# A change to a kernel

A Trainium2 kernel in raw Bass. Each change is traced through the code before it is run; then its result is given, and at the end why.

## The inputs

From the reference program:

~~~python
kernel_name = 'mk_hybrid_d1_jaxref_r8_f5af06'
~~~

The reference program's inputs, by name, type and shape:

~~~text
L0_attn_a_x: float32 [8, 512, 128]
L0_attn_a_norm_w: float32 [128]
L0_attn_a_Wq: float32 [128, 128]
L0_attn_a_Wk: float32 [128, 128]
L0_attn_a_Wv: float32 [128, 128]
L0_attn_a_Wqf: float32 [8, 16]
L0_attn_a_Wkf: float32 [8, 16]
L0_attn_a_Wout: float32 [256, 128]
L0_attn_b_xk: float32 [4, 128, 128]
L0_attn_b_xv: float32 [4, 128, 128]
L0_attn_b_time_decay: float32 [128, 1]
L0_attn_b_time_first: float32 [128, 1]
L0_attn_b_time_mix_k: float32 [1, 1, 128]
L0_attn_b_time_mix_v: float32 [1, 1, 128]
L0_attn_b_time_mix_r: float32 [1, 1, 128]
L0_attn_b_Wk: float32 [128, 128]
L0_attn_b_Wv: float32 [128, 128]
L0_attn_b_Wr: float32 [128, 128]
L0_attn_b_Wo: float32 [128, 128]
L0_ffn_router_w: float32 [128, 8]
L0_ffn_router_b: float32 [8]
L0_ffn_w1: float32 [8, 128, 1024]
L0_ffn_w2: float32 [8, 512, 128]
~~~

## The kernel

This version passes the check below. Parts that the changes do not touch are left out, as marked.

~~~python
import concourse.bass as bass
from concourse import mybir
from contextlib import ExitStack
F32 = mybir.dt.float32
BF16 = mybir.dt.bfloat16
I32 = mybir.dt.int32
U32 = mybir.dt.uint32
ALU = mybir.AluOpType
ACT = mybir.ActivationFunctionType
AX = mybir.AxisListType
P = 128
B = 8
T = 512
TPB = T // P
NT = B * TPB
H = 16
HD = P // H
FEAT = 16
WIN = 64
NW = T // WIN
NP = H // 2
PARTS = 3
ROWS = 6 * HD
HALF = 64
NEG = -1.0e30
SLOTSC = 3
E = 8
FFN = 512
KF = FFN // P
# ... lines 30 to 37 left out
class Chain:
    def __init__(self, engine, sem):
        self.engine, self.sem, self.base, self.n = engine, sem, 0, 0
    def at(self, base):
        self.base, self.n = base, 0
    def link(self, ins):
        self.n += 1
        ins.then_inc(self.sem, 1)
        self.engine.wait_ge(self.sem, self.base + self.n)
# ... lines 47 to 56 left out
def build(nc, x_in, norm_w, Wq, Wk, Wv, Wqf, Wkf, Wout, xk_in, xv_in, time_decay, time_first,
# ... lines 58 to 62 left out
    with ExitStack() as ctx:
        def sb(name, shape, dt=F32):
            return ctx.enter_context(nc.sbuf_tensor(name, shape, dt))
        X = sb("X", [P, NT, P])
        ident = sb("ident", [P, P])
        identb = sb("identb", [P, P], BF16)
# ... lines 69 to 91 left out
LOADED = 16 * 4
# ... lines 93 to 98 left out
        before, after, ahead = b > 0, b + 1 < B, b + 2 < B
# ... lines 100 to 123 left out
def build_attention(nc, x_tiles, norm_w, Wq, Wk, Wv, Wqf, Wkf, Wout, X, ident, identb, mv, rstd, stats, half):
    LIN = [[(0, 0)], [(1, 0)], [(2, 0), (3, 2 * P)]]
    NL = 4 * len(LIN)
    NU = NL + 4
    RP = 4
    LAG = 3
    SUM = 16
    GROUPS = [(0, 4), (4, 8), (8, 16), (16, 24), (24, 32)]
# ... lines 132 to 138 stand in the diff
        def sem(name):
            return ctx.enter_context(nc.semaphore(name))
        def both(name):
            return [sem(name + "_even"), sem(name + "_odd")]
        sc = ctx.enter_context(nc.psum_tensor("scores", [P, SLOTSC, 1024], F32))
        acc = ctx.enter_context(nc.psum_tensor("acc", [P, 2, T], F32))
        qs = [sb(f"qs{u}", [P, NP, T], BF16) for u in range(2)]
        ks = [sb(f"ks{u}", [P, WIN + NP * T], BF16) for u in range(2)]
        k2s = [sb(f"k2s{u}", [P, NP, T], BF16) for u in range(2)]
        maskq = sb("maskq", [P, NW, P], BF16)
        vpad = [sb(f"vpad{u}", [P, NW, H, 32]) for u in range(2)]
        prob = sb("prob", [P, RP, 2, 1024])
        parts = sb("parts", [P, 2, 3, PARTS, T], BF16)
# ... lines 152 to 158 stand in the diff
        den, rden = sb("den", [P, TPB * H]), sb("rden", [P, TPB * H])
        ytok = sb("ytok", [P, 2, TPB, P])
        yT = sb("yT", [P, 2, T])
        wo = sb("wo", [P, 2, P])
        wq, wk, wv = sb("wq", [P, P]), sb("wk", [P, P]), sb("wv", [P, P])
        nw = sb("nw", [P, 1])
        wqfT, wkfT = sb("wqfT", [FEAT, HD]), sb("wkfT", [FEAT, HD])
        qrep, krep = sb("qrep", [FEAT, HD, H]), sb("krep", [FEAT, HD, H])
        wqp, wkp = sb("wqp", [P, P]), sb("wkp", [P, P])
        wkpT, wk2 = sb("wkpT", [P, P]), sb("wk2", [P, P])
        same = sb("same", [P, H])
# ... lines 170 to 172 left out
        x_in_s, w_in_s, wo_s = [sem(f"x_loaded{g}") for g in range(len(GROUPS))], sem("w_loaded"), sem("wout_loaded")
        const_s, pads_s, vpad_s, maskq_s = sem("consts"), sem("pads_ready"), both("vpad_zeroed"), sem("maskq_ready")
        pch, vch = sem("pool_steps"), sem("dve_steps")
        stat_s, scale_s, resid_s = sem("stats_done"), sem("scales_done"), sem("residual_ready")
        weights_s, feat_s, wkpT_s, wk2_s = sem("weights_ready_q"), sem("feat_done"), sem("wkpT_ready"), sem("wk2_ready")
        feat_ps, wkpT_ps, wk2_ps = sem("feat_psum"), sem("wkpT_psum"), sem("wk2_psum")
        hn_s, hnT_s, hT_s = sem("hn_ready"), sem("hnT_psum"), sem("hT_ready")
# ... lines 180 to 186 stand in the diff
        mjob, tjob, ujob, njob, bjob, ojob = (sem(n) for n in (
            "max_scores", "negmax_transposed", "unit_scores", "sums_transposed", "y_transposed", "out_ready"))
        maxed, split_s, exped, normed, backed, added = (sem(n) for n in (
            "max_done", "negmax_split", "weights_ready", "normalised", "yT_ready", "out_added"))
        pv_s, copied = sem("unit_summed"), sem("sums_copied")
        pe_go, sp_go = sem("pe_goes"), sem("sp_goes")
        block = ctx.enter_context(nc.Block())
        def unit_no(b, n):
            return b * NU + n
        def scores_read(b, n, a):
# ... lines 197 to 204 stand in the diff
            def store(b, n, part):
                u = b % 2
                for m, (kp, qp) in enumerate(PRODUCTS):
                    if (qp if n == 0 else kp) == part:
                        sp.dma_start(parts_dram[n, b, m], parts[:, u, n, part]).then_inc(stored[u], 16)
            def store_qk(b):
# ... lines 211 to 214 left out
                for n in range(2):
                    for part in range(1, PARTS):
                        store(b, n, part)
            def store_k2(b):
                sp.wait_ge(k21_s, b + 1)
                store(b, 2, 0)
# ... lines 221 to 249 stand in the diff
            sp.dma_start(nw[:], norm_w.rearrange("(p a) -> p a", a=1)).then_inc(w_in_s, 16)
            with nc.allow_non_contiguous_dma("128 numbers"):
                sp.dma_start(wqfT[:], Wqf.rearrange("d f -> f d")).then_inc(w_in_s, 16)
                sp.dma_start(wkfT[:], Wkf.rearrange("d f -> f d")).then_inc(w_in_s, 16)
            for g in range(1, len(GROUPS)):
                load_x(g)
            for y in range(2):
                for g in range(4):
# ... lines 258 to 271 stand in the diff
                    store_qk(b + 2)
                    store_k2(b + 2)
                    sp.wait_ge(stored[b % 2], SPLIT * (b // 2 + 2))
                    sp.wait_ge(exped, scores_read(b, NL - 1, 1))
                    load_k2(b + 2)
                    sp.wait_ge(exped, scores_read(b, NU - 1, 1))
                    load_qk(b + 2)
        @block.gpsimd
        def _(pool):
            ch = Chain(pool, pch)
            def scales(g):
                part = slice(*GROUPS[g])
                pool.wait_ge(stat_s, g + 1)
                ch.link(nc.gpsimd.tensor_scalar(t1[:, part], mv[:, part, 1], EPS_LN, None, ALU.add))
                ch.link(nc.gpsimd.tensor_tensor(rstd[:, part], t1[:, part], half[:, part], ALU.pow))
                ch.link(nc.gpsimd.tensor_tensor(t1[:, part], rstd[:, part], rstd[:, part], ALU.mult))
                ch.link(nc.gpsimd.tensor_tensor(t1[:, part], t1[:, part], mv[:, part, 1], ALU.mult))
                ch.link(nc.gpsimd.tensor_scalar(t1[:, part], t1[:, part], EPS_RMS, None, ALU.add))
                ch.link(nc.gpsimd.tensor_tensor(r2[:, part], t1[:, part], half[:, part], ALU.pow))
                nc.gpsimd.tensor_tensor(hs[:, part], rstd[:, part], r2[:, part], ALU.mult).then_inc(scale_s, 1)
# ... lines 292 to 296 left out
            for d in range(HD):
                ch.link(nc.gpsimd.affine_select(out=same[:], in_=same[:], compare_op=ALU.not_equal, fill=0.5,
                                                base=-H * d, pattern=[[-1, H]], channel_multiplier=1))
            ch.link(nc.gpsimd.tensor_copy(identb[:], ident[:]))
# ... lines 301 to 306 stand in the diff
                ch.link(nc.gpsimd.affine_select(out=m, in_=m, compare_op=ALU.is_ge, fill=NEG, base=0,
                                                pattern=[[0, NW], [1, P]], channel_multiplier=-1))
                ch.link(nc.gpsimd.affine_select(out=m, in_=m, compare_op=ALU.is_ge, fill=NEG, base=WIN,
                                                pattern=[[0, NW], [-1, P]], channel_multiplier=1))
            nc.gpsimd.memset(maskq[:, 0, 0:WIN], NEG).then_inc(maskq_s, 1)
            ch.link(nc.gpsimd.memset(vpad[1][:], 0.0))
# ... lines 313 to 324 stand in the diff
                        m = prob[:, n % RP, a, :].rearrange("p (h n) -> p h n", h=2)[:, :, col:col + P]
                        sel = nc.gpsimd.affine_select(out=m, in_=m, compare_op=ALU.is_ge, fill=0.0, base=0,
                                                      pattern=[[0, 2], [1, P]], channel_multiplier=-1)
                    sel.then_inc(masked_s, 1)
                if (kind, n, a) == ("unit", NL, 0):
                    pool.wait_ge(hn_s, b + 1)
                    for t in range(b * TPB, b * TPB + TPB):
                        r = nc.gpsimd.tensor_scalar(X[:, t, :], X[:, t, :], gain[:, t:t + 1], shift[:, t:t + 1],
# ... lines 333 to 335 left out
        def _(act):
            for kind, b, n, a, slot in jobs:
                u = b % 2
                ps = sc[:, slot, :]
                if kind == "kweight":
                    act.wait_ge(wkpT_ps, 1)
                    nc.scalar.activation(wkpT[:], ps[:, 0:P], ACT.Copy).then_inc(wkpT_s, 1)
                if kind == "k2weight":
                    act.wait_ge(wk2_ps, 1)
                    nc.scalar.activation(wk2[:], ps[:, 0:P], ACT.Copy).then_inc(wk2_s, 1)
                if kind == "turn":
# ... lines 347 to 349 left out
                    nc.scalar.activation(hT[:, u, WIN:], ps[:, 0:T], ACT.Copy).then_inc(hT_s, 1)
                if kind == "qk":
# ... lines 352 to 354 left out
                    nc.scalar.activation(parts[:, u, 0:2, 0, :], ps.rearrange("p (n t) -> p n t", n=2), ACT.Copy)\
                        .then_inc(qk1_s, 1)
                if kind == "k2":
                    act.wait_ge(k2_s, b + 1)
                    nc.scalar.activation(parts[:, u, 2, 0, :], ps[:, 0:T], ACT.Copy).then_inc(k21_s, 1)
                if kind == "v":
                    act.wait_ge(v_s, b + 1)
                    act.wait_ge(vpad_s[u], 2)
# ... lines 363 to 371 stand in the diff
                if kind == "unit":
                    act.wait_ge(ujob, scores_read(b, n, a))
                    if unit_no(b, n) >= RP:
                        act.wait_ge(pv_s, unit_no(b, n) - RP + 1)
                    if n < NL:
                        w = max(col + (TPB - kc) * P for kc, col in LIN[n % len(LIN)])
                        nc.scalar.activation(prob[:, n % RP, a, :].rearrange("p (h n) -> p h n", h=2)[:, :, 0:w],
                                             ps.rearrange("p (h n) -> p h n", h=2)[:, :, 0:w],
# ... lines 380 to 384 left out
        def _(dve):
            V = nc.vector
            ch = Chain(dve, vch)
            def statistics(g):
                lo, hi = GROUPS[g]
# ... lines 390 to 396 left out
            def tokens_in(b):
                dve.wait_ge(scale_s, group_of[b] + 1)
                if b >= 2:
                    dve.wait_ge(hnT_s, b - 1)
                for t in range(TPB):
                    k = b * TPB + t
                    h = V.tensor_scalar(hn[:, b % 2, t, :], X[:, k, :], mv[:, k, 0:1], hs[:, k:k + 1], ALU.subtract,
                                        ALU.mult)
                h.then_inc(hn_s, 1)
            def copy_sums(b, c):
                last = (NL // 2 - 1, NL - 1, NL + 1, NU - 1)[c]
                dve.wait_ge(pv_s, unit_no(b, last) + 1)
                V.tensor_copy(sums_sb[:, c // 2, c % 2, :], acc[:, c % 2, :]).then_inc(copied, 1)
            copy_at = {}
            for b in range(B):
# ... lines 412 to 421 stand in the diff
                V.tensor_scalar(dst[:].rearrange("p (d h) -> p h d", h=H), w[:].rearrange("p (h d) -> p h d", d=HD),
                                nw[:], None, ALU.mult)
            V.tensor_scalar(wv[:], wv[:], nw[:], None, ALU.mult)
            V.tensor_copy(qrep[:], wqfT[:].unsqueeze(2).broadcast_to([FEAT, HD, H]))
# ... lines 426 to 433 stand in the diff
                if kind == "feat":
                    dve.wait_ge(const_s, 1)
# ... lines 436 to 441 stand in the diff
                    ch.link(V.tensor_tensor(rem[:, 0:2], src, parts[:, u, 0:2, 0, :], ALU.subtract))
                    V.sem_inc(qkrem_s, 1)
# ... lines 444 to 446 left out
                if kind == "k2":
                    dve.wait_ge(k21_s, b + 1)
                    ch.link(V.tensor_tensor(rem[:, 2], ps[:, 0:T], parts[:, u, 2, 0, :], ALU.subtract))
                    V.sem_inc(k2rem_s, 1)
                    ch.link(V.tensor_copy(parts[:, u, 2, 1, :], rem[:, 2]))
                    V.tensor_tensor(parts[:, u, 2, 2, :], rem[:, 2], parts[:, u, 2, 1, :], ALU.subtract)\
# ... lines 453 to 460 stand in the diff
                    dve.wait_ge(tjob, b + 1)
                    tr = ps[0:NP * NW, 0:P]
                    ch.link(V.tensor_copy(nm[:, u, 0, :], tr))
                    ch.link(V.tensor_tensor(nr[:], tr, nm[:, u, 0, :], ALU.subtract))
                    ch.link(V.tensor_copy(nm[:, u, 1, :], nr[:]))
                    V.tensor_tensor(nm[:, u, 2, :], nr[:], nm[:, u, 1, :], ALU.subtract).then_inc(split_s, 1)
                if kind == "norm":
# ... lines 468 to 471 left out
                    V.tensor_tensor(ytok[:, n].rearrange("p t (h d) -> p (t h) d", d=HD), s[:, :, 0:HD],
                                    rden[:].unsqueeze(2).broadcast_to([P, TPB * H, HD]), ALU.mult).then_inc(normed, 1)
                if kind == "out":
                    dve.wait_ge(ojob, b + 1)
                    dve.wait_ge(resid_s, b + 1)
                    x = X[:, b * TPB:b * TPB + TPB, :].rearrange("p t d -> p (t d)")
# ... lines 478 to 484 stand in the diff
                        copy_sums(*copy_at[unit_no(b, n)])
                    if n == NU - 2 and b + 3 < B:
                        tokens_in(b + 3)
                    if (b, n) == (B - 1, NU - 1):
                        copy_sums(B - 1, 2)
                        copy_sums(B - 1, 3)
        @block.tensor
        def _(pe):
            free = [None] * SLOTSC
            def take(slot, reader, value):
                if free[slot]:
                    pe.wait_ge(*free[slot])
                    pe.sem_inc(pe_go, 1)
                free[slot] = (reader, value)
            def half_of(hh):
                return slice(HALF * hh, HALF * hh + HALF)
            def lin_scores(u, j, part, a, slot):
                p = j + 4 * a
                for kc, col in LIN[part]:
                    for hh in range(2):
                        rows = slice(HALF * hh, HALF * hh + ROWS)
                        at = T * hh + col
                        mm = nc.tensor.matmul(sc[:, slot, at:at + T - P * kc], k2s[u][rows, p, P * kc:P * kc + P],
                                              qs[u][rows, p, P * kc:], start=True, stop=True)
                return mm
            def win_scores(u, j, a, slot):
                p = j + 4 * a
                for f, n in ((0, 1), (1, NW - 1)):
                    for hh in range(2):
                        eye = identb[half_of(hh), half_of(hh)].unsqueeze(1).broadcast_to([HALF, n, WIN])
                        nc.tensor.matmul(sc[:, slot, T * hh + WIN * f:T * hh + WIN * (f + n)], maskq[half_of(hh), f, :], eye,
                                         start=f == 0, stop=False, skip_group_check=True)
                for w in range(NW):
                    for hh in range(2):
                        rows = slice(HALF * hh, HALF * hh + ROWS + PARTS)
                        at = T * hh + WIN * w
                        mm = nc.tensor.matmul(sc[:, slot, at:at + WIN], ks[u][rows, T * p + WIN * w:T * p + WIN * w + P],
                                              qs[u][rows, p, WIN * w:WIN * w + WIN], start=False, stop=True,
# ... lines 523 to 539 stand in the diff
                    j, todo = n // len(LIN), [(2 * kc + 1, P * kc, T - P * kc, [T * hh + col for hh in range(2)])
                                              for kc, col in LIN[n % len(LIN)]]
                    opens = n % len(LIN) == 0 and j % 2 == 0
                else:
                    j, todo = n - NL, [(w, WIN * w, WIN, [T * hh + WIN * w for hh in range(2)]) for w in range(NW)]
                    opens = j % 2 == 0
                for x, (w, col, width, at) in enumerate(todo):
                    for a in range(2):
                        for hh in range(2):
                            g = a + 2 * hh
                            mm = nc.tensor.matmul(acc[32 * g:32 * g + 32, j // 2, col:col + width],
                                                  vpad[u][:, w, 4 * g + j, :], prob[:, n % RP, a, at[hh]:at[hh] + width],
                                                  start=opens and x == 0, stop=True, skip_group_check=True)
                return mm
            def unit_sums(b, n):
                if n == 0:
                    pe.wait_ge(vready, 2 * b + 2)
# ... lines 557 to 562 stand in the diff
                    pe.wait_ge(exped, scores_read(b, n, 1))
                sums(b % 2, n).then_inc(pv_s, 1)
            for kind, b, n, a, slot in jobs:
                u = b % 2
                if kind == "feat":
# ... lines 568 to 571 left out
                if kind == "kweight":
                    take(slot, wkpT_s, 1)
                    pe.wait_ge(const_s, 1)
                    nc.tensor.transpose(sc[:, slot, 0:P], wkp[:], ident[:]).then_inc(wkpT_ps, 1)
                if kind == "k2weight":
# ... lines 577 to 579 left out
                    nc.tensor.matmul(sc[:, slot, 0:P], wkpT[:], feat[:], start=True, stop=True).then_inc(wk2_ps, 1)
# ... lines 581 to 586 left out
                if kind == "qk":
                    take(slot, qkrem_s, b + 1)
                    pe.wait_ge(hT_s, b + 1)
                    for x, w in enumerate((wqp, wkp)):
                        mm = nc.tensor.matmul(sc[:, slot, T * x:T * x + T], w[:], hT[:, u, WIN:], start=True, stop=True)
                    mm.then_inc(qk_s, 1)
                if kind == "k2":
                    take(slot, k2rem_s, b + 1)
                    if b == 0:
                        pe.wait_ge(wk2_s, 1)
# ... lines 597 to 604 stand in the diff
                    if a == 0 and n == 0:
                        pe.wait_ge(qk_loaded[u], LOADED * (b // 2 + 1))
                        pe.sem_inc(pe_go, 1)
# ... lines 608 to 614 stand in the diff
                    take(slot, exped, scores_read(b, n, a))
                    if n < NL:
                        lin_scores(u, n // len(LIN), n % len(LIN), a, slot).then_inc(ujob, 1)
                    else:
                        win_scores(u, n - NL, a, slot).then_inc(ujob, 1)
# ... lines 620 to 624 left out
                if kind == "max":
                    take(slot, maxed, b * NP + n + 1)
                    if n == 0:
                        pe.wait_ge(qk_loaded[u], LOADED * (b // 2 + 1))
                        pe.sem_inc(pe_go, 1)
                        pe.wait_ge(maskq_s, 1)
                        pe.sem_inc(pe_go, 1)
                    max_scores(u, n, slot).then_inc(mjob, 1)
# ... lines 633 to 639 stand in the diff
                    pe.wait_ge(copied, 4 * b + 2 * n + 2)
                    for t in range(TPB):
                        for y in range(2):
                            tr = nc.tensor.transpose(sc[:, slot, P * (2 * t + y):P * (2 * t + y) + P],
                                                     sums_sb[:, n, y, P * t:P * t + P], ident[:])
                    tr.then_inc(njob, 1)
                if kind == "back":
# ... lines 647 to 653 left out
                if kind == "out":
                    take(slot, added, b + 1)
                    if b == 0:
                        pe.wait_ge(wo_s, 8 * 16)
                        pe.sem_inc(pe_go, 1)
                    pe.wait_ge(backed, b + 1)
                    for t in range(TPB):
                        for k in range(2):
                            mm = nc.tensor.matmul(sc[:, slot, P * t:P * t + P], yT[:, k, P * t:P * t + P], wo[:, k, :],
                                                  start=k == 0, stop=k == 1)
                    mm.then_inc(ojob, 1)
def normalise_tokens(nc, dve, ch, X, xn, stats, mv, rstd, stat_s, scale_s, xn_s, ready=None):
    for q in range(LN + 1):
        if q < LN:
            if ready:
                ready(q)
            part_stats(nc, ch, X, stats, mv, q).then_inc(stat_s, 1)
# ... lines 671 to 682 left out
def build_route(nc, name, X, xn, ident, mv, rstd, stats, half, router_w, router_b, tokens, expert,
                pmax, xn_dram, weights):
    with ExitStack() as ctx:
        def sb(n, shape, dt=F32):
            return ctx.enter_context(nc.sbuf_tensor(f"{name}_{n}", shape, dt))
        def sem(n):
            return ctx.enter_context(nc.semaphore(f"{name}_{n}"))
        trp = ctx.enter_context(nc.psum_tensor(f"{name}_trp", [P, 2, T], F32))
        logit_ps = ctx.enter_context(nc.psum_tensor(f"{name}_logit_ps", [P, NT, E], F32))
        cnt_ps = ctx.enter_context(nc.psum_tensor(f"{name}_cnt_ps", [P, 2, 512], F32))
        token_ps = ctx.enter_context(nc.psum_tensor(f"{name}_token_ps", [P, 3, SLOTS], F32))
# ... lines 694 to 700 left out
        before, oneb = sb("before", [P, P], BF16), sb("oneb", [P, P], BF16)
        ones = sb("ones", [P, E * NT])
        tot, cum, place = (sb(n, [P, E, NT]) for n in ("tot", "cum", "place"))
        count, tiles, end, off = (sb(n, [P, E]) for n in ("count", "tiles", "end", "off"))
# ... lines 705 to 716 left out
        r_in, w_in, stat_s, scale_s, xn_s, tr_s, xT_s, logit_s = (sem(n) for n in (
            "router_loaded", "weights_loaded", "stats_done", "scales_done", "xn_ready", "xn_transposed", "xT_ready",
            "logits_ready"))
        tile_s, lane_s, token_s, pmax_s, xn_out = (sem(n) for n in (
            "tiles_marked", "lanes_marked", "tokens_psum", "pmax_ready", "tokens_stored"))
        const_s, pch, vch, shift_s, exp_s, hot_s, cnt_s = (sem(n) for n in (
# ... lines 723 to 761 left out
        def _(act):
            for b in range(B):
# ... lines 764 to 766 left out
                nc.scalar.activation(xT[:, b % 2, :], trp[:, b % 2, :], ACT.Copy).then_inc(xT_s, 1)
# ... lines 768 to 771 left out
            nc.scalar.activation(intile[:, :, 1, :], intile[:, :, 2, :], ACT.Copy, scale=part[:]).then_inc(lane_s, 1)
        @block.tensor
        def _(pe):
            pe.wait_ge(r_in, 32)
            for b in range(B + 1):
# ... lines 777 to 783 left out
                if b:
                    pe.wait_ge(xT_s, b)
                    for t in range(TPB):
                        mm = nc.tensor.matmul(logit_ps[:, TPB * (b - 1) + t, :], xT[:, (b - 1) % 2, P * t:P * t + P],
                                              rw[:], start=True, stop=True)
                    mm.then_inc(logit_s, 1)
# ... lines 790 to 796 left out
            for t in range(NT):
                if t % TPB == 0:
                    pe.wait_ge(tile_s, 3 + t // TPB)
                mm = nc.tensor.matmul(token_ps[:].rearrange("p a s -> p (a s)"), atlane[:, t, :],
                                      intile[:, t, :, :].rearrange("p a s -> p (a s)"), start=t == 0, stop=t == NT - 1)
            mm.then_inc(token_s, 1)
        @block.vector
        def _(dve):
# ... lines 805 to 807 left out
            dve.wait_ge(logit_s, B)
# ... lines 809 to 869 left out
def build_experts(nc, name, ident, w1s, w2s, expert, tokens, xn_dram, y_dram):
    R = 8
    Q = 4
    AHEAD = 4
    with ExitStack() as ctx:
        def sb(n, shape, dt=F32):
            return ctx.enter_context(nc.sbuf_tensor(f"{name}_{n}", shape, dt))
        sems = []
        def sem(n):
            sems.append(nc.alloc_semaphore(f"{name}_{n}"))
            return sems[-1]
# ... lines 881 to 885 left out
        y_ps = ctx.enter_context(nc.psum_tensor(f"{name}_y_ps", [P, 2, 512], F32))
# ... lines 887 to 889 left out
        loaded = [sem(f"tile_loaded{u}") for u in range(R)]
        stored = [sem(f"tile_stored{u}") for u in range(R)]
        tr_s, xT_s, a_s, g_s, silu_s, hg_s, hgtr_s, hgT_s, y_s, yo_s, pch, pe_go, pool_go = (sem(n) for n in (
# ... lines 893 to 905 left out
        def has(s, lo, hi=SLOTS):
            return not isinstance(s, int) or lo <= s < hi
        @block.gpsimd
        def _(pool):
            ch = Chain(pool, pch)
            def load(s, u):
                ch.link(nc.gpsimd.tensor_copy(index[:, u:u + 1, :], tokens[:, bass.ds(s, 1), :]))
                pool.sem_inc(pool_go, 1)
                nc.gpsimd.indirect_dma_start(
                    out=xt[:, u, :], out_offset=None, in_=xn_dram,
                    in_offset=bass.IndirectOffsetOnAxis(ap=index[:, u, 0:1], axis=0)).then_inc(loaded[u], 16)
            def step(i, u):
                s, a = i * R + u, (u + AHEAD) % R
                if has(s + AHEAD, 0):
                    if has(s + AHEAD, R):
                        pool.wait_ge(stored[a], (i + (u + AHEAD) // R) * 16)
                        pool.sem_inc(pool_go, 1)
                    ch.at(s + AHEAD)
                    load(s + AHEAD, a)
                if has(s, 0):
                    pool.wait_ge(yo_s, s + 1)
                    pool.sem_inc(pool_go, 1)
# ... lines 928 to 936 left out
        def _(act):
            def step(i, u):
# ... lines 939 to 944 left out
                if has(s, 1, SLOTS + 1):
# ... lines 946 to 948 left out
                    nc.scalar.activation(hgT[:, v], hid_ps[:], ACT.Copy).then_inc(hgT_s, 1)
# ... lines 950 to 975 left out
        def _(pe):
# ... lines 977 to 982 left out
            def step(i, u):
                s, d, n = i * R + u, (u - 2) % R, (u + 1) % R
                if has(s, 0):
# ... lines 986 to 988 left out
                    if has(s, 2):
                        pe.wait_ge(hg_s, s - 1)
                        pe.sem_inc(pe_go, 1)
                    nc.tensor.matmul(up[:, u % 2, 0, :], xT[:, u, :], wa, start=True, stop=True).then_inc(a_s, 1)
                if has(s, 1, SLOTS + 1):
# ... lines 994 to 996 left out
                    pe.sem_inc(pe_go, 1)
# ... lines 998 to 1002 left out
                if has(s, 0, SLOTS - 1):
                    pe.wait_ge(loaded[n], (i + (u == R - 1)) * 16 + 16)
                    pe.wait_ge(xT_s, s + 1)
                    pe.sem_inc(pe_go, 1)
                    transpose_x(n).then_inc(tr_s, 1)
                if has(s, 2, SLOTS + 2):
# ... lines 1009 to 1012 left out
                    pe.sem_inc(pe_go, 1)
                    for k in range(KF):
                        mm = nc.tensor.matmul(y_ps[:, d % 2, 0:P], hgT[:, d % Q, k, :], wd[k], start=k == 0, stop=k == KF - 1)
                    mm.then_inc(y_s, 1)
            pe.wait_ge(loaded[0], 16)
            transpose_x(0).then_inc(tr_s, 1)
            steps(pe, step)
def build_combine(nc, name, X, yg, y_dram, out_tiles):
    Q = 8
    with ExitStack() as ctx:
# ... lines 1023 to 1026 left out
        def _(sp):
# ... lines 1028 to 1030 left out
            for q in range(NT // Q):
                sp.wait_ge(add_s, q + 1)
                sp.dma_start(out_tiles[:, Q * q:Q * q + Q, :], X[:, Q * q:Q * q + Q, :]).then_inc(out_s, 16)
# ... lines 1034 to 1040 left out
def build_rwkv(nc, X, yg, y_dram, xn, ident, mv, rstd, stats, half, time_decay, time_first, mix_k, mix_v, mix_r,
# ... lines 1042 to 1050 left out
    with ExitStack() as ctx:
        def sb(n, shape, dt=F32):
            return ctx.enter_context(nc.sbuf_tensor(f"rwkv_{n}", shape, dt))
        sems = []
        def sem(n):
            sems.append(nc.alloc_semaphore(f"rwkv_{n}"))
            return sems[-1]
        ctx.callback(nc.all_engine_barrier)
        ctx.callback(nc.clear_and_free_semaphores, sems)
        ps = ctx.enter_context(nc.psum_tensor("rwkv_ps", [P, 2, 3, T], F32))
        ops = ctx.enter_context(nc.psum_tensor("rwkv_out", [P, 2, T], F32))
# ... lines 1062 to 1073 left out
        w_in, tr_s, w_s, stat_s, scale_s, xn_s, xtr_s, xT_s = (sem(n) for n in (
            "loaded", "w_transposed", "w_ready", "stats_done", "scales_done", "xn_ready", "x_transposed",
            "xT_ready"))
        got = [sem(f"gathered{q}") for q in range(LN)]
        k_s, v_s, r_s, kmin_s, kc_s, er_s, er1_s, kv_s, fkc_s, fkv_s, sk_s, sv_s, num_s, dr_s, rd_s, o_s, out_s, add_s, x_s = (
            sem(n) for n in ("k_psum", "v_psum", "r_psum", "k_clamped", "k_exp", "r_exp", "r_exp_plus_one", "kv_ready",
                             "first_k", "first_kv", "k_scanned", "kv_scanned", "numerator", "denominator", "reciprocal", "o_ready", "out_psum", "added",
                             "experts_added"))
        pch, vch, ach, lam_s = (sem(n) for n in ("pool_steps", "dve_steps", "act_steps", "lam_ready"))
        pool_go = sem("pool_goes")
# ... lines 1084 to 1096 left out
        def _(pool):
# ... lines 1098 to 1107 left out
            def output(b, u):
                pool.wait_ge(rd_s, b + 1)
                pool.sem_inc(pool_go, 1)
                nc.gpsimd.tensor_tensor(o[:, u, :], num[:, u, :], rd[:, u, :], ALU.mult).then_inc(o_s, 1)
            def body(b, k, u, first, last):
# ... lines 1113 to 1117 left out
                pool.sem_inc(pool_go, 1)
                ch.link(nc.gpsimd.tensor_tensor(dn[:, u, :], fkc[:, u, :], sk[:, u, 0:T], ALU.add))
                pool.sem_inc(pool_go, 1)
# ... lines 1121 to 1124 left out
                pool.sem_inc(pool_go, 1)
# ... lines 1126 to 1130 left out
                pool.sem_inc(pool_go, 1)
# ... lines 1132 to 1135 left out
            pool.wait_ge(num_s, B)
            output(B - 1, 1)
        @block.scalar
        def _(act):
# ... lines 1140 to 1144 left out
            for b in range(B):
                act.wait_ge(xtr_s, b + 1)
                nc.scalar.activation(xT[:, b, 1:], ops[:, b % 2, :], ACT.Copy).then_inc(xT_s, 1)
            act.wait_ge(lam_s, 2)
            def body(b, k, u, first, last):
# ... lines 1150 to 1156 left out
                nc.scalar.activation(fkc[:, u, :], kc[:, u, :], ACT.Copy, scale=etf[:]).then_inc(fkc_s, 1)
                act.wait_ge(r_s, b + 1)
                nc.scalar.activation(er[:, u, :], ps[:, u, 2, :], ACT.Exp, scale=-1.0).then_inc(er_s, 1)
                act.wait_ge(er_s, b + 1)
                nc.scalar.activation(er1[:, u, :], er[:, u, :], ACT.Copy, bias=1.0).then_inc(er1_s, 1)
# ... lines 1162 to 1164 left out
                nc.scalar.activation(fkv[:, u, :], kv[:, u, :], ACT.Copy, scale=etf[:]).then_inc(fkv_s, 1)
            batches(act, body)
        @block.tensor
        def _(pe):
# ... lines 1169 to 1179 left out
            def products(b, u):
                for k, s in enumerate((k_s, v_s, r_s)):
# ... lines 1182 to 1184 left out
                    nc.tensor.matmul(ps[:, u, k, :], wold[:, k, :], prev, start=False, stop=True).then_inc(s, 1)
            def body(b, k, u, first, last):
# ... lines 1187 to 1193 left out
                for t in range(TPB):
                    mm = nc.tensor.matmul(ops[:, u, P * t:P * t + P], o[:, u, P * t:P * t + P], wT[:, 3, :],
                                          start=True, stop=True)
                mm.then_inc(out_s, 1)
            pe.wait_ge(w_s, 1)
            pe.wait_ge(xT_s, B)
# ... lines 1200 to 1203 left out
        def _(dve):
# ... lines 1205 to 1222 left out
            def clamp(b, u):
                dve.wait_ge(k_s, b + 1)
                V.tensor_scalar(kmin[:, u, :], ps[:, u, 0, :], K_CLAMP, None, ALU.min).then_inc(kmin_s, 1)
# ... lines 1226 to 1232 left out
            def body(b, k, u, first, last):
# ... lines 1234 to 1237 left out
                V.tensor_tensor(kv[:, u, :], ps[:, u, 1, :], kc[:, u, :], ALU.mult).then_inc(kv_s, 1)
# ... lines 1239 to 1268 left out
~~~

## The check

Each version is built for the chip and then run in the instruction-level simulator with its race detector on. The run must end, and the outputs must be finite and agree with the reference within bounds. A version can fail by a data race, a semaphore race, a deadlock, NaN or inf, wrong values, a read of memory that it has not written, or a refusal by the build. The simulator fills memory that was never written with NaN and refuses most reads of bytes that still belong to an earlier tile.

## Change 1, to the kernel above

~~~diff
--- before.py
+++ after.py
@@ -132,7 +132,7 @@
     group_of = [next(g for g, (lo, hi) in enumerate(GROUPS) if b * TPB < hi) for b in range(B)]
     jobs = plan()
     parts_dram = nc.dram_tensor("parts_dram", (3, B, len(PRODUCTS), P, T), BF16).ap()
-    negmax_dram = nc.dram_tensor("negmax_dram", (B, 2, PARTS, NP * NW, WIN), BF16).ap()
+    negmax_dram = nc.dram_tensor("negmax_dram", (B, NP * NW, PARTS * P), BF16).ap()
     with ExitStack() as ctx:
         def sb(name, shape, dt=F32):
             return ctx.enter_context(nc.sbuf_tensor(name, shape, dt))
@@ -152,7 +152,7 @@
         rem = sb("rem", [P, 3, T])
         hn = sb("hn", [P, 2, TPB, P])
         hT = sb("hT", [P, 2, WIN + T])
-        mx = sb("mx", [P, 2, NP, NW])
+        mx = sb("mx", [P, 2, 2, NP, NW // 2])
         nm = sb("nm", [NP * NW, 2, PARTS, P], BF16)
         nr = sb("nr", [NP * NW, P])
         sums_sb = sb("sums_sb", [P, 2, 2, T])
@@ -180,7 +180,7 @@
         qk_s, k2_s, v_s = sem("qk_psum"), sem("k2_psum"), sem("v_psum")
         qk1_s, qkrem_s, qk_split = sem("qk_first_part"), sem("qk_rest"), sem("qk_split")
         k21_s, k2rem_s, k2_split = sem("k2_first_part"), sem("k2_rest"), sem("k2_split")
-        vready = sem("v_spread")
+        vready, vmoved = sem("v_spread"), sem("v_moved")
         stored, qk_loaded, k2_loaded = both("parts_stored"), both("qk_loaded"), both("k2_loaded")
         nm_stored, nm_loaded = both("negmax_stored"), both("negmax_loaded")
         masked_s = sem("lin_masked")
@@ -197,8 +197,11 @@
             return 2 * unit_no(b, n) + a + 1
         def masks(b, n):
             return 2 * (b * NL + n) + 2
+        def values(u, odd, s):
+            return vpad[u][:].rearrange("p (t o) (h s) r -> p o s t h r", o=2, s=2)[:, odd, s, :, :, SUM * s:SUM * s + HD]
         @block.sync
         def _(sp):
+            qk_issued, k2_issued = [0, 0], [0, 0]
             def load_x(g):
                 lo, hi = GROUPS[g]
                 sp.dma_start(X[:, lo:hi, :], x_tiles[:, lo:hi, :]).then_inc(x_in_s[g], 16)
@@ -221,29 +224,32 @@
                 sp.wait_ge(k2_split, b + 1)
                 for part in range(1, PARTS):
                     store(b, 2, part)
-            def load(b, n, dst, loaded):
+            def load(b, n, dst, loaded, issued):
                 src = parts_dram[n, b].rearrange("m (d x h) t -> x (m d) (h t)", x=2, h=NP)
                 for hh in range(2):
                     rows = slice(hh * HALF, hh * HALF + ROWS)
+                    issued[b % 2] += 1
                     sp.dma_start(dst(rows), src[hh]).then_inc(loaded[b % 2], 16)
+                    if b >= 2:
+                        sp.wait_ge(loaded[b % 2], 16 * issued[b % 2])
             def load_qk(b):
                 u = b % 2
-                load(b, 0, lambda rows: qs[u][rows, :, :].rearrange("r h t -> r (h t)"), qk_loaded)
-                load(b, 1, lambda rows: ks[u][rows, WIN:], qk_loaded)
+                load(b, 0, lambda rows: qs[u][rows, :, :].rearrange("r h t -> r (h t)"), qk_loaded, qk_issued)
+                load(b, 1, lambda rows: ks[u][rows, WIN:], qk_loaded, qk_issued)
             def load_k2(b):
                 u = b % 2
-                load(b, 2, lambda rows: k2s[u][rows, :, :].rearrange("r h t -> r (h t)"), k2_loaded)
+                load(b, 2, lambda rows: k2s[u][rows, :, :].rearrange("r h t -> r (h t)"), k2_loaded, k2_issued)
             def negmax(b):
                 u = b % 2
                 sp.wait_ge(split_s, b + 1)
-                for hh in range(2):
-                    sp.dma_start(negmax_dram[b, hh].rearrange("c k q -> k c q"),
-                                 nm[:, u, :, WIN * hh:WIN * hh + WIN]).then_inc(nm_stored[u], 16)
-                sp.wait_ge(nm_stored[u], 32 * (b // 2 + 1))
+                sp.dma_start(negmax_dram[b], nm[:, u].rearrange("k c q -> k (c q)")).then_inc(nm_stored[u], 16)
+                sp.wait_ge(nm_stored[u], 16 * (b // 2 + 1))
+                rows = negmax_dram[b].rearrange("(h k) (c f q) -> h f c k q", h=2, f=2, q=WIN)
                 for hh in range(2):
                     lo = HALF * hh + ROWS
-                    sp.dma_start(qs[u][lo:lo + PARTS, :, :].rearrange("c p t -> c (p t)"),
-                                 negmax_dram[b, hh].rearrange("c k q -> c (k q)")).then_inc(nm_loaded[u], 16)
+                    for f in range(2):
+                        sp.dma_start(qs[u][lo:lo + PARTS, :, :].rearrange("c m (w f q) -> c f (m w) q", f=2, q=WIN)[:, f],
+                                     rows[hh, f]).then_inc(nm_loaded[u], 16)
             load_x(0)
             for dst, src in ((wq, Wq), (wk, Wk), (wv, Wv)):
                 sp.dma_start(dst[:], src).then_inc(w_in_s, 16)
@@ -258,14 +264,15 @@
                     lo = 64 * y + SUM * g
                     sp.dma_start(wo[lo:lo + SUM, :, :], Wout.rearrange("(k g y r) n -> g y r k n", k=2, g=4, y=2)[g, y])\
                         .then_inc(wo_s, 16)
+            sp.wait_ge(pads_s, 1)
             for b in range(2):
                 store_qk(b)
                 store_k2(b)
                 sp.wait_ge(stored[b], SPLIT)
+                load_k2(b)
+                load_qk(b)
                 if b == 0:
-                    sp.wait_ge(pads_s, 1)
-                load_qk(b)
-                load_k2(b)
+                    sp.wait_ge(qk_loaded[0], LOADED)
             for b in range(B):
                 negmax(b)
                 if b + 2 < B:
@@ -301,6 +308,7 @@
             nc.gpsimd.memset(hT[:, :, 0:WIN], 0.0).then_inc(const_s, 1)
             scales(0)
             scales(1)
+            scales(2)
             ch.link(nc.gpsimd.memset(maskq[:], 0.0))
             for lo in (0, WIN):
                 m = maskq[lo:lo + WIN, :, :]
@@ -313,12 +321,21 @@
             for s in range(2):
                 nc.gpsimd.memset(vpad[1][:].rearrange("p w (h s) r -> p (w h) s r", s=2)
                                  [:, :, s, SUM * s + HD:SUM * s + HD + 1], 1.0).then_inc(vpad_s[1], 1)
-            for g in range(2, len(GROUPS)):
+            for g in range(3, len(GROUPS)):
                 scales(g)
             ch.link(nc.gpsimd.tensor_scalar(shift[:], mv[:, :, 0], -1.0, None, ALU.mult))
             ch.link(nc.gpsimd.tensor_tensor(shift[:], shift[:], rstd[:], ALU.mult))
             ch.link(nc.gpsimd.tensor_scalar(gain[:], rstd[:], 1.0, None, ALU.add))
             for kind, b, n, a, slot in jobs:
+                if kind == "v":
+                    u = b % 2
+                    pool.wait_ge(vready, 2 * b + 2)
+                    if b:
+                        pool.wait_ge(masked_s, masks(b - 1, 6))
+                    for s in range(2):
+                        ch.link(nc.gpsimd.tensor_copy(values(u, 0, s)[WIN:], values(u, 1, s)[0:WIN]))
+                        ch.link(nc.gpsimd.tensor_copy(values(u, 0, s)[0:WIN, 1:], values(u, 1, s)[WIN:, 0:TPB - 1]))
+                    pool.sem_inc(vmoved, 1)
                 if kind == "unit" and n < NL:
                     pool.wait_ge(exped, scores_read(b, n, a))
                     for kc, col in LIN[n % len(LIN)]:
@@ -363,9 +380,8 @@
                     if b >= 2:
                         act.wait_ge(pv_s, (b - 1) * NU)
                     for s in range(2):
-                        nc.scalar.activation(
-                            vpad[u][:].rearrange("p w (h s) r -> p (w h) s r", s=2)[:, :, s, SUM * s:SUM * s + HD],
-                            ps.rearrange("p (wh s d) -> p wh s d", s=2, d=HD)[:, :, s, :], ACT.Copy).then_inc(vready, 1)
+                        nc.scalar.activation(values(u, 1, s), ps[:, 0:T].rearrange("p (t h s d) -> p s t h d", t=TPB, s=2, d=HD)[:, s],
+                                             ACT.Copy).then_inc(vready, 1)
                 if kind == "back":
                     act.wait_ge(bjob, b + 1)
                     nc.scalar.activation(yT[:].rearrange("p k t -> p (k t)"), ps, ACT.Copy).then_inc(backed, 1)
@@ -412,10 +428,6 @@
                 for c, last in enumerate((NL // 2 - 1, NL - 1, NL + 1, NU - 1)):
                     copy_at[unit_no(b, last) + LAG] = (b, c)
             V.memset(ks[0][:], 1.0)
-            ch.link(V.memset(vpad[0][:], 0.0))
-            for s in range(2):
-                V.memset(vpad[0][:].rearrange("p w (h s) r -> p (w h) s r", s=2)
-                         [:, :, s, SUM * s + HD:SUM * s + HD + 1], 1.0).then_inc(vpad_s[0], 1)
             statistics(0)
             dve.wait_ge(w_in_s, 96)
             for dst, w in ((wqp, wq), (wkp, wk)):
@@ -426,8 +438,6 @@
             V.tensor_copy(krep[:], wkfT[:].unsqueeze(2).broadcast_to([FEAT, HD, H])).then_inc(weights_s, 1)
             statistics(1)
             V.memset(ks[1][:], 1.0).then_inc(pads_s, 1)
-            tokens_in(0)
-            tokens_in(1)
             for kind, b, n, a, slot in jobs:
                 u = b % 2
                 ps = sc[:, slot, :]
@@ -436,6 +446,9 @@
                     dve.wait_ge(feat_ps, 1)
                     V.tensor_tensor(feat[:].rearrange("p (d h) -> p d h", h=H), ps[:, 0:P].rearrange("p (d h) -> p d h", h=H),
                                     same[:].unsqueeze(1).broadcast_to([P, HD, H]), ALU.mult).then_inc(feat_s, 1)
+                    tokens_in(0)
+                if kind == "k2weight":
+                    tokens_in(1)
                 if kind == "qk":
                     dve.wait_ge(qk1_s, b + 1)
                     src = ps.rearrange("p (n t) -> p n t", n=2)
@@ -453,8 +466,12 @@
                         .then_inc(k2_split, 1)
                     if b == 0:
                         statistics(2)
+                        ch.link(V.memset(vpad[0][:], 0.0))
+                        for s in range(2):
+                            V.memset(vpad[0][:].rearrange("p w (h s) r -> p (w h) s r", s=2)
+                                     [:, :, s, SUM * s + HD:SUM * s + HD + 1], 1.0).then_inc(vpad_s[0], 1)
+                    if b == 1:
                         tokens_in(2)
-                    if b == 1:
                         statistics(3)
                         statistics(4)
                 if kind == "negmax":
@@ -478,7 +495,7 @@
                     V.tensor_tensor(x, ps[:, 0:T], x, ALU.add).then_inc(added, 1)
                 if kind == "max":
                     dve.wait_ge(mjob, b * NP + n + 1)
-                    V.tensor_reduce(mx[:, u, n, :], ps.rearrange("p (w k) -> p w k", w=NW), AX.X, ALU.max,
+                    V.tensor_reduce(mx[:, u, :, n, :], ps.rearrange("p (h w k) -> p h w k", h=2, k=P), AX.X, ALU.max,
                                     negate=True).then_inc(maxed, 1)
                 if kind == "unit" and a == 1:
                     if unit_no(b, n) in copy_at:
@@ -523,17 +540,19 @@
                                               skip_group_check=True)
                 return mm
             def max_scores(u, m, slot):
-                for f in range(2):
-                    for hh in range(2):
-                        nc.tensor.matmul(sc[half_of(hh), slot, T * f:T * f + T], identb[half_of(hh), half_of(hh)],
-                                         maskq[half_of(hh), 4 * f:4 * f + 4, :], start=True, stop=False,
-                                         skip_group_check=True)
-                    for w in range(4 * f, 4 * f + 4):
-                        for hh in range(2):
-                            rows = slice(HALF * hh, HALF * hh + ROWS)
-                            mm = nc.tensor.matmul(sc[half_of(hh), slot, P * w:P * w + P], qs[u][rows, m, WIN * w:WIN * w + WIN],
-                                                  ks[u][rows, T * m + WIN * w:T * m + WIN * w + P], start=False, stop=True,
-                                                  skip_group_check=True)
+                tiles = [(hh, f) for hh in range(2) for f in range(2)]
+                for hh, f in tiles:
+                    nc.tensor.matmul(sc[half_of(f), slot, T * hh:T * hh + T], identb[half_of(hh), half_of(hh)],
+                                     maskq[half_of(hh), f::2, :], start=True, stop=False,
+                                     skip_group_check=True)
+                for wq in range(NW // 2):
+                    for hh, f in tiles:
+                        rows = slice(HALF * hh, HALF * hh + ROWS)
+                        w = 2 * wq + f
+                        mm = nc.tensor.matmul(sc[half_of(f), slot, T * hh + P * wq:T * hh + P * wq + P],
+                                              qs[u][rows, m, WIN * w:WIN * w + WIN],
+                                              ks[u][rows, T * m + WIN * w:T * m + WIN * w + P], start=False, stop=True,
+                                              skip_group_check=True)
                 return mm
             def sums(u, n):
                 if n < NL:
@@ -557,6 +576,8 @@
                 opens = (0, NL // 2, NL, NL + 2)
                 if n in opens and 4 * b + opens.index(n) >= 2:
                     pe.wait_ge(copied, 4 * b + opens.index(n) - 1)
+                if n == NL:
+                    pe.wait_ge(vmoved, b + 1)
                 if n < NL:
                     pe.wait_ge(masked_s, masks(b, n))
                 else:
@@ -597,8 +618,8 @@
                     nc.tensor.matmul(sc[:, slot, 0:T], wk2[:], hT[:, u, WIN:], start=True, stop=True).then_inc(k2_s, 1)
                 if kind == "v":
                     take(slot, vready, 2 * b + 2)
-                    for w in range(NW):
-                        mm = nc.tensor.matmul(sc[:, slot, P * w:P * w + P], hT[:, u, WIN * w:WIN * w + P], wv[:],
+                    for t in range(TPB):
+                        mm = nc.tensor.matmul(sc[:, slot, P * t:P * t + P], hT[:, u, WIN + P * t:WIN + P * t + P], wv[:],
                                               start=True, stop=True)
                     mm.then_inc(v_s, 1)
                 if kind == "unit":
@@ -608,7 +629,7 @@
                         pe.wait_ge(k2_loaded[u], LOADED // 2 * (b // 2 + 1))
                         pe.sem_inc(pe_go, 1)
                     if a == 0 and n == NL:
-                        pe.wait_ge(nm_loaded[u], 32 * (b // 2 + 1))
+                        pe.wait_ge(nm_loaded[u], 64 * (b // 2 + 1))
                         pe.sem_inc(pe_go, 1)
                         pe.wait_ge(maskq_s, 1)
                         pe.sem_inc(pe_go, 1)
@@ -633,7 +654,7 @@
                 if kind == "negmax":
                     take(slot, split_s, b + 1)
                     pe.wait_ge(maxed, b * NP + NP)
-                    nc.tensor.transpose(sc[0:NP * NW, slot, 0:P], mx[:, u, :, :].rearrange("p m w -> p (m w)"),
+                    nc.tensor.transpose(sc[0:NP * NW, slot, 0:P], mx[:, u].rearrange("p h m w -> p (h m w)"),
                                         ident[:]).then_inc(tjob, 1)
                 if kind == "norm":
                     take(slot, normed, 2 * b + n + 1)
~~~

### Trace

1. Hunks in order.
- `negmax_dram` becomes (B, 64, 384). `mx` becomes [P,2,2,8,4], the same size.
- `vmoved` is a new semaphore, and `values()` a new view of `vpad`.
- `load` gains an issue count and self-waits for b >= 2.
- `negmax` does one store and four loads.
- SP waits `pads_s` earlier, loads k2 before qk, and waits for `qk_loaded[0]`.
- Pool runs `scales(2)` earlier and gains a "v" job of four copies.
- ACT writes only odd windows of `vpad`.
- DVE moves the `vpad[0]` memsets and `tokens_in(0..2)`, and reduces into the new `mx` layout.
- PE: `max_scores` changes banks and partitions, `unit_sums` waits `vmoved`, v does four matmuls, the `nm_loaded` target becomes 64, and the `negmax` transpose reads the new view.

2. Do the v matmuls deliver the old windows? Old window w held tokens 64(w-1)..64w+63. New t reads `hT[:, u, WIN + P * t:WIN + P * t + P]`, which is tokens 128t..128t+127, exactly window 2t+1. The last read ends at 64+512=576, the row length. The ACT source `p (t h s d) -> p s t h d` has t=4, s=2, d=8, so h=8 and the shape is [P,4,8,8]. `values(u,1,s)` is also [P,4,8,8], at columns 16s..16s+7. The ones column 16s+8 stays untouched.

3. Even windows. Window 2t holds tokens 128t-64..128t+63. Its upper half is the lower half of window 2t+1: `values(u, 0, s)[WIN:]` from `values(u, 1, s)[0:WIN]`. Its lower half is the upper half of window 2t-1: `[0:WIN, 1:]` from `[WIN:, 0:TPB - 1]`. Window 0's lower half (t=0) is never copied and keeps the memset zero, which equals the old product with zero `hT`. Both buffers are zeroed in full, so no NaN is left there. The copies are SBUF to SBUF in fp32 with three free dims, and every one is linked, so cores reading another core's partitions are covered by a wait.

4. Ordering on `vpad`. Pool waits `vready` at 2b+2; ACT made those increments after `vpad_s[u]` reached 2 and, from b=2, after `pv_s` reached (b-1)*16, so all sums of b-2 are done. For b=2 that is 16, the units of batch 0. The even-window write is therefore behind its old readers. Readers ahead: linear sums use w = 2kc+1, odd only; window sums start at n=12, where `pe.wait_ge(vmoved, b + 1)` stands. `vmoved` rises once per v job, after the last link. PE and Pool both reading odd windows is harmless.

5. Can Pool's new waits lock? `masked_s` is raised by Pool itself. `masks(b - 1, 6)` for b=1 is 14, so the v job of batch 1 must stand after unit 6 of batch 0 in `plan()`. The body of `plan()` is left out, so this position is not visible. If v stands there or later, the wait only drains the queue. The wait for `vready` needs PE and ACT. Their work before v needs masks of earlier units only, which Pool has already issued, and the sums of b-2 come before any sum of b-1. No printed line closes a cycle.

6. Startup on DVE. `vpad[0]` is now zeroed in job k2 of b=0. ACT's v(0) waits for it, so k2(0) must precede v(0) in ACT's order; again `plan()` is hidden. Pool's `scales(2)` waits for `stat_s` 3, raised in the same k2(0) job. Pool's later `maskq_s` is needed by PE's "max", which also needs `qk_loaded[0]`, and that needs `store_k2(0)`, so k2(0) already had to come first. `const_s` is raised before `scales(0)`, so feat and kweight are not held. `tokens_in(0)` and `tokens_in(1)` need `scale_s` 1 and 2, which Pool raises first. `tokens_in(2)` in k2(1) needs `scale_s` 3, which follows `statistics(2)`, and precedes `statistics(3)` harmlessly.

7. SP. `pads_s` follows `statistics(1)`, whose X load and the weight loads were issued earlier on SP. It covers both `ks` memsets. After b=0, `qk_issued[0]` is 4 and the semaphore 64=LOADED, so the new wait is met exactly. For b=2 the first load waits 80, then 96, 112, 128; PE waits 128. k2: 32 after b=0, then 48, 64; PE waits 64. One DMA is in flight per wait, so no partial count can satisfy it early. For b=6 the qk counts run 208..256, PE's target being 256.

8. `max_scores`. Tile (hh,f) reads SBUF rows from 64hh and writes partitions 64f.. in bank hh of the slot. The mask matmul takes windows f, f+2, f+4, f+6: 4*128=512 columns, one bank. `identb` [64,64] is identity on half hh, and both mask halves are built alike. Does a start clear a neighbour's bits? The Trainium skill's PSUM page says a zero region is bank × written quadrants. (0,0) takes quadrants 0-1 and (0,1) quadrants 2-3 of bank 0, so they are disjoint. Row tiles now sit in different banks, so that page's warning on two row tiles in one bank is respected. Score matmul w=2wq+f lands at 512hh+128wq, matching its mask.

9. Reduce and transpose. Input [P,2,4,128] gives [P,2,4] into `mx[:, u, :, n, :]`. All eight n fill the 64 values. The transpose gives rows (hh,m,wq), columns (f,q).

10. Negmax through DRAM. The store is [64,384] on both sides. The read splits h=2, k=32, c=3, f=2, q=64, giving [3,32,64]. The destination `c m (w f q)` has w=4; m steps 512 and w steps 128, so (m w) merges into 32. Column 128wq+64f+q is 64w+q for w=2wq+f, the proper query. Waits: the store is 16 per use, `16 * (b // 2 + 1)`; the loads are 4*16=64 per use, matching PE's `64 * (b // 2 + 1)`. The read follows the store's full count.

11. Weighing. Layouts, counts and tile positions all agree. What remains is the hidden order in `plan()`: v(b) after unit 6 of b-1, and k2(0) before v(0). Either one wrong would be a deadlock. The explicit index 6 reads as taken from that plan, but no printed line proves it. The riskiest new access is Pool's write of the even windows, closed by `pool.wait_ge(vready, 2 * b + 2)` in front and `pe.wait_ge(vmoved, b + 1)` behind. The forecast is a pass, with deadlock the main alternative.

Verdict before the run: it passes the check (chance of passing: 75 in 100).

### Result

The version passed the check. It also gave the right result on a Trainium2 chip.

## Why change 1 passed

A near version failed with a data race:

~~~text
RaceCondition: Serialization hazard (Pool instruction with Q7 core 4 writing SBUF partitions 64-79 then Pool instruction with Q7 core 0 writing SBUF partitions 64-79): the earlier instruction is Pool instruction #88 and engine Pool is only synchronized with Pool instructions through #80 when the current instruction issues; two Q7 cores both reading, or both writing, the same 16 SBUF partitions at the same time can corrupt data and hang the Pool engine (seen on trn2 hardware). Make the Pool engine wait for the earlier instruction's completion before it issues the current one.
Earlier instruction:
[cut]
~~~

From that version to this one:

~~~diff
--- before.py
+++ after.py
@@ -331,4 +331,6 @@
                     u = b % 2
                     pool.wait_ge(vready, 2 * b + 2)
+                    if b:
+                        pool.wait_ge(masked_s, masks(b - 1, 6))
                     for s in range(2):
                         ch.link(nc.gpsimd.tensor_copy(values(u, 0, s)[WIN:], values(u, 1, s)[0:WIN]))
~~~

Most exposed was the first Pool copy of a v job. `values(u, 0, s)[WIN:]` starts at partition 64, and Q7 cores count from the operand's start, so core 0 writes 64-79. An instruction over all 128 partitions gives 64-79 to core 4. The message as printed does not name the earlier instruction, but the wait that removes the fault is on `masked_s`, which only the masks raise. It is a mask's `affine_select` on `prob`: it is not a `ch.link`, and without the added line Pool does not wait for it. The two instructions touch different tensors, but the rule concerns the cores' partitions, not the bytes.

The near version lacks only `pool.wait_ge(masked_s, masks(b - 1, 6))`. Its message reports core 4, then core 0, both writing 64-79, with Pool synchronised only through #80 while the earlier instruction is #88. The rule and its remedy, a Pool wait for completion, come from the message; the GPSIMD page adds that Pool program order is no barrier between cores.

masks(b-1, 6) is 2·(12(b-1)+6)+2, so 14 for b=1: both halves of units 0 to 6. With the wait, those masks have ended; that no later mask stands before the v job depends on the left-out `plan()`, and the pass agrees with it. For b=0, the linked `shift` and `gain` steps stand in front. The four copies are each linked, which orders them among themselves and before the next mask. The chip run was also correct.

The trace in hindsight. The forecast was right, but the hazard that decides the case was not named. Step 3 came nearest: "every one is linked, so cores reading another core's partitions are covered by a wait" holds among the four copies, but says nothing of the unlinked mask before the first one. Step 5 is false in "the wait only drains the queue": that drain is what prevents the race between cores. Step 11 names the `vready` and `vmoved` waits as closing the riskiest access; they order the data, not Pool's own cores. Recounts of 14, 16, 64, 80 to 128 and 208 to 256 hold. Steps 5 and 6 rested on the left-out `plan()`; the pass settles that its order causes no deadlock.

To carry over. When a Pool copy that shifts partitions is added, map Q7 cores from each operand's start and check that Pool waits for the completion of the preceding unlinked Pool instruction, even if it touches another tensor.
